# A change to a kernel

A Trainium2 kernel in raw Bass. Each change is traced through the code before it is run; then its result is given, and at the end why.

## The inputs

From the reference program:

~~~python
kernel_name = 'mk_early_fusion_d1_tok_img768_r4_8fd924'
~~~

The reference program's inputs, by name, type and shape:

~~~text
x: float32 [64, 96, 96, 3]
txt: float32 [64, 32, 192]
L0_tok_W: float32 [768, 192]
L0_tok_b: float32 [192]
L0_attn_Wq: float32 [192, 192]
L0_attn_Wk: float32 [192, 192]
L0_attn_Wv: float32 [192, 192]
L0_attn_Wo: float32 [192, 192]
L0_attn_proj: float32 [64, 16]
L0_ffn_in_weight: float32 [768, 192]
L0_ffn_in_bias: float32 [768]
L0_ffn_out_weight: float32 [768, 192]
~~~

## The kernel

This version passes the check below. Parts that the changes do not touch are left out, as marked.

~~~python
from contextlib import ExitStack
import numpy as np
import concourse.bass as bass
from concourse import mybir
from concourse.alu_op_type import AluOpType as ALU
F32 = mybir.dt.float32
F32R = mybir.dt.float32r
ACT = mybir.ActivationFunctionType
AX_X = mybir.AxisListType.X
P = 128
IMAGES, SIDE, CHANNELS, PATCH = 64, 96, 3, 16
GRID = SIDE // PATCH
PATCHES = GRID * GRID
TEXT = 32
SEQ = PATCHES + TEXT
DIM, HEADS = 192, 12
DH = DIM // HEADS
FEAT = 64
# ... lines 19 to 24 left out
REST = DIM - P
PAIRS = HEADS // 2
HALF = DIM // 2
VW = DH + 1
QUAD = 32
G = 4
GROUPS = IMAGES // G
GT = G * SEQ
# ... lines 33 to 36 left out
FT = 256
F_ITERS = IMAGES * SEQ // FT
def split_passes(hi0, lo0, hi1, lo1, x_hi0, x_lo0, x_st1):
    return [(hi0, x_hi0), (lo0, x_hi0), (hi0, x_lo0), (hi1, x_st1), (lo1, x_st1[0:REST])]
def ge(eng, semaphore, value):
    if not isinstance(value, int) or value > 0:
        eng.wait_ge(semaphore, value)
def embed_phase(nc, x_tiles, tok_w, tok_b, txt, tokens):
    with ExitStack() as ctx:
        def sb(name, shape, dt=F32):
            return ctx.enter_context(nc.sbuf_tensor(name, shape, dt))
        def sem(name):
            return ctx.enter_context(nc.semaphore(name))
# ... lines 50 to 57 left out
        acc = [ctx.enter_context(nc.psum_tensor(f"emb_acc{s}", [P, 512], F32)) for s in range(SUB)]
# ... lines 59 to 73 left out
        def _(sp):
            sp.dma_start(w_raw[:], tok_w.rearrange("(c p) n -> p c n", p=P)).then_inc(weights_in, 16)
            sp.dma_start(bias[:], tok_b.unsqueeze(0).to_broadcast([P, DIM])).then_inc(weights_in, 16)
# ... lines 77 to 79 left out
            sp.dma_start(tokens[:, PATCHES:SEQ, :], txt).then_inc(text_done, 16)
            sp.wait_ge(text_done, 16)
        @block.scalar
        def _(act):
            def emit(t):
                ge(act, all_loaded, 16 * t + 16)
                for s in range(SUB):
                    ge(act, mm_done[s], t)
                    nc.scalar.activation(x_hi[:, s], raw[:, t, :, s * P:(s + 1) * P],
                                         ACT.Copy).then_inc(hi_done[s], 1)
# ... lines 90 to 109 left out
        def _(pe):
            pe.wait_ge(w_split, 2)
            def emit(t):
                for s in range(SUB):
                    ge(pe, lo_done[s], t + 1)
                    ge(pe, out_done[s], t)
                    for c in range(KC):
                        for n, (x, w) in enumerate(((x_hi, w_hi), (x_hi, w_lo), (x_lo, w_hi))):
                            last = nc.tensor.matmul(acc[s][:, 0:DIM], x[:, s, c], w[:, c],
                                                    start=(c == 0 and n == 0), stop=(c == KC - 1 and n == 2))
                    last.then_inc(mm_done[s], 1)
# ... lines 121 to 132 left out
def attention_phase(nc, tokens, w_all, proj_t, mixed):
    with ExitStack() as ctx:
        def sb(name, shape, dt=F32):
            return ctx.enter_context(nc.sbuf_tensor(name, shape, dt))
        def ps(name, shape):
            return ctx.enter_context(nc.psum_tensor(name, shape, F32))
        def sem(name):
            return ctx.enter_context(nc.semaphore(name))
# ... lines 141 to 146 left out
        ident = sb("ident", [P, P])
        proj_raw = sb("proj_raw", [QUAD, P])
        proj_sc = sb("proj_sc", [QUAD, P])
        proj_st = sb("proj_st", [3 * QUAD, P], F32R)
        sel_raw = sb("sel_raw", [QUAD, HEADS // 2 * FEAT])
        sel = sb("sel", [P, HEADS * FEAT], F32R)
        diag_w = sb("diag_w", [HALF, QUAD])
        eps_tile = sb("eps_tile", [P, 1])
        pow_tile = sb("pow_tile", [SEQ, G])
        ln_eps = sb("ln_eps", [SEQ, G])
        h_in = sb("h_in", [SEQ, G, DIM])
        bn_st = sb("bn_st", [SEQ, G, 6])
        bn_mv = sb("bn_mv", [SEQ, G, 2])
        var_eps = sb("var_eps", [SEQ, G])
        rstd = sb("rstd", [SEQ, G])
        carrier = sb("carrier", [1, 1])
        xn = sb("xn", [SEQ, G, DIM])
        xt0 = sb("xt0", [P, 2, GT], F32R)
        xt1 = sb("xt1", [P, GT], F32R)
        qk_hi = sb("qk_hi", [HALF, 4, GT], F32R)
# ... lines 167 to 173 stand in the diff
        nb_q = sb("nb_q", [P, GT], F32R)
# ... lines 175 to 185 stand in the diff
        h_out = sb("h_out", [SEQ, G, DIM])
        tr = [ps("tr0", [P, 512]), ps("tr1", [P, 512])]
        pj = [ps("pj0", [P, 512]), ps("pj1", [P, 512])]
        wide = ps("wide", [P, 4, 512])
        const_in = sem("const_in")
        const_chain = sem("const_chain")
        const_w = sem("const_w")
        const_pool = sem("const_pool")
        h_loaded = sem("h_loaded")
        stats = sem("stats")
        moments = sem("moments")
        var_ready = sem("var_ready")
        rstd_ready = sem("rstd_ready")
        xn_ready = sem("xn_ready")
        x_transposed = sem("x_transposed")
        xt_hi = sem("xt_hi")
        xt_lo = sem("xt_lo")
        qk_mm = sem("qk_mm")
        qk_hi_ready = sem("qk_hi_ready")
        qk_sq_ready = sem("qk_sq_ready")
        qk_lo_ready = sem("qk_lo_ready")
        stacked = sem("stacked")
        v_mm = sem("v_mm")
        v_ready = sem("v_ready")
        dash_mm = sem("dash_mm")
        maxed = sem("maxed")
        diag_mm = sem("diag_mm")
        bounds_tr = sem("bounds_tr")
        stab_ready = sem("stab_ready")
        bound_k_ready = sem("bound_k_ready")
        nbk_hi = sem("nbk_hi")
        nbk_ready = sem("nbk_ready")
        nbq_hi = sem("nbq_hi")
        nbq_ready = sem("nbq_ready")
        fq_mm = sem("fq_mm")
        fk_mm = sem("fk_mm")
        qp_exp = sem("qp_exp")
        kp_exp = sem("kp_exp")
        qp_ready = sem("qp_ready")
        kp01_ready = sem("kp01_ready")
        kp23_ready = sem("kp23_ready")
# ... lines 227 to 234 stand in the diff
        res_loaded = sem("res_loaded")
        res_ready = sem("res_ready")
        h_stored = sem("h_stored")
        block = ctx.enter_context(nc.Block())
        def tok(b):
            return slice(b * SEQ, (b + 1) * SEQ)
        def passes(c0, c1, x0, x1, t):
            return split_passes(w0_hi[:, c0:c1], w0_lo[:, c0:c1], w1_hi[:, c0:c1], w1_lo[0:REST, c0:c1],
                                x0[:, 0, t], x0[:, 1, t], x1[:, t])
        LOOP_FROM, LOOP_TO = 3, GROUPS - 3
        def pipeline(eng, emit):
            def single(i):
                emit(i, i % 2, [0 <= i + d < GROUPS for d in (-2, -1, 0, 1, 2)])
            for i in range(LOOP_FROM):
                single(i)
            with eng.Fori(LOOP_FROM, LOOP_TO, 2) as i:
                emit(i, LOOP_FROM % 2, [True] * 5)
                emit(i + 1, (LOOP_FROM + 1) % 2, [True] * 5)
            for i in range(LOOP_TO, GROUPS + 2):
                single(i)
        @block.sync
        def _(sp):
            sp.dma_start(w0_raw[:], w_all[0:P, :]).then_inc(const_in, 16)
            sp.dma_start(w1_raw[0:REST], w_all[P:DIM, :]).then_inc(const_in, 16)
            sp.dma_start(w1_raw[REST:P], w_all[P:DIM, :]).then_inc(const_in, 16)
            sp.wait_ge(const_pool, 1)
            for r in range(2):
                sp.dma_start(proj_raw[r * DH:(r + 1) * DH, r * FEAT:(r + 1) * FEAT], proj_t).then_inc(const_in, 16)
# ... lines 263 to 269 left out
            def stack_up(g, par):
                ge(sp, fq_mm, PAIRS * (g - 1))
                ge(sp, qk_hi_ready, 4 * (g + 1))
                for j in range(3):
                    for row in (0, 2):
                        sp.dma_start(stack[par][row * QUAD:(row + 1) * QUAD, :, j].bitcast(F32),
                                     qk_hi[j * QUAD:(j + 1) * QUAD].bitcast(F32)).then_inc(stacked, 16)
                ge(sp, qk_lo_ready, 4 * (g + 1))
                for j in range(3):
                    sp.dma_start(stack[par][QUAD:2 * QUAD, :, j].bitcast(F32),
                                 qk_lo[j * QUAD:(j + 1) * QUAD].bitcast(F32)).then_inc(stacked, 16)
# ... lines 281 to 284 left out
            def emit(i, par, exists):
                prev2, prev, cur, nxt, nxt2 = exists
                if nxt2:
                    load(i + 2)
                if prev2:
# ... lines 290 to 292 left out
                    if prev:
                        load_residual(i - 1)
                if nxt:
                    stack_up(i + 1, 1 - par)
            pipeline(sp, emit)
            sp.wait_ge(h_stored, 16 * GROUPS)
        @block.gpsimd
        def _(pool):
            nc.gpsimd.memset(proj_raw[:], 0.0).then_inc(const_pool, 1)
            nc.gpsimd.memset(ident[:], 1.0).then_inc(const_chain, 1)
            nc.gpsimd.memset(sel_raw[:], -1.0).then_inc(const_chain, 1)
            nc.gpsimd.memset(diag_w[:], 0.5 * DH ** -0.5).then_inc(const_chain, 1)
# ... lines 305 to 307 left out
            nc.gpsimd.memset(v_aug[:], 1.0).then_inc(const_pool, 1)
            nc.gpsimd.memset(context[:], 0.0).then_inc(const_pool, 1)
# ... lines 310 to 312 left out
            nc.gpsimd.affine_select(out=ident[:], in_=ident[:], compare_op=ALU.is_equal, fill=0.0,
                                    base=0, pattern=[[-1, P]], channel_multiplier=1).then_inc(const_pool, 1)
            nc.gpsimd.affine_select(out=sel_raw[:], in_=sel_raw[:], compare_op=ALU.is_ge, fill=0.0,
                                    base=0, pattern=[[1, HEADS // 2 * FEAT]],
                                    channel_multiplier=-FEAT).then_inc(const_chain, 1)
            nc.gpsimd.affine_select(out=diag_w[:], in_=diag_w[:], compare_op=ALU.is_ge, fill=0.0,
                                    base=0, pattern=[[-DH, QUAD]], channel_multiplier=1).then_inc(const_chain, 1)
            pool.wait_ge(const_chain, 8)
            nc.gpsimd.affine_select(out=sel_raw[:], in_=sel_raw[:], compare_op=ALU.is_ge, fill=0.0,
                                    base=FEAT - 1, pattern=[[-1, HEADS // 2 * FEAT]],
                                    channel_multiplier=FEAT).then_inc(const_pool, 1)
            nc.gpsimd.affine_select(out=diag_w[:], in_=diag_w[:], compare_op=ALU.is_ge, fill=0.0,
                                    base=DH - 1, pattern=[[DH, QUAD]],
# ... lines 326 to 334 left out
            def emit(i, par, exists):
                prev2, prev, cur, nxt, nxt2 = exists
                if cur:
                    for b in (2, 3):
                        ge(pool, kp_exp, G * i + b + 1)
                        nc.gpsimd.tensor_tensor(kp[:, b], kp[:, b],
                                                eps_tile[0:SEQ].to_broadcast([SEQ, HEADS * FEAT]),
# ... lines 342 to 344 left out
                if cur:
                    for p in range(PAIRS):
                        ge(pool, qp_exp, PAIRS * i + p + 1)
                        nc.gpsimd.tensor_tensor(qp[:, p], qp[:, p], eps_tile[:].to_broadcast([P, GT]),
# ... lines 349 to 351 left out
        def _(act):
            def transposed_hi(g):
                ge(act, v_mm, G * g)
                ge(act, x_transposed, 2 * g + 1)
                nc.scalar.activation(xt0[:, 0], pj[1][:, 0:GT], ACT.Copy).then_inc(xt_hi, 1)
                ge(act, x_transposed, 2 * g + 2)
                nc.scalar.activation(xt1[0:REST], pj[0][0:REST, 0:GT], ACT.Copy).then_inc(xt_hi, 1)
            def qk_parts(g, par, chunks):
                if chunks[0] == 0:
                    ge(act, stacked, 16 * 9 * g)
                    ge(act, diag_mm, g - 1)
                for c in chunks:
                    ge(act, qk_mm, 4 * g + c + 1)
                    nc.scalar.activation(qk_hi[:, c], pj[c % 2][0:HALF, 0:GT],
                                         ACT.Copy).then_inc(qk_hi_ready, 1)
                    nc.scalar.activation(qk_sq[par][:, c], pj[c % 2][0:HALF, 0:GT],
                                         ACT.Square).then_inc(qk_sq_ready, 1)
            def exp_k(g):
                ge(act, ctx_mm, G * g)
                for b in range(G):
                    ge(act, fk_mm, G * g + b + 1)
                    w = 2 * ((b + 1) % 2)
                    nc.scalar.activation(kp[:, b].rearrange("p (a c) -> p a c", a=2),
                                         wide[0:SEQ, w:w + 2, 0:3 * P], ACT.Exp).then_inc(kp_exp, 1)
            def exp_q(g):
                ge(act, att_mm, G * g)
# ... lines 378 to 429 stand in the diff
            step = [0]
            def chained(ins):
                step[0] += 1
                ins.then_inc(const_w, 1)
                dve.wait_ge(const_w, step[0])
            dve.wait_ge(const_in, 16 * 5)
            chained(nc.vector.tensor_copy(w0_hi[:], w0_raw[:]))
            chained(nc.vector.tensor_copy(w1_hi[:], w1_raw[:]))
            chained(nc.vector.tensor_tensor(w0_lo[:], w0_raw[:], w0_hi[:].bitcast(F32), ALU.subtract))
            chained(nc.vector.tensor_tensor(w1_lo[:], w1_raw[:], w1_hi[:].bitcast(F32), ALU.subtract))
            chained(nc.vector.tensor_scalar(proj_sc[:], proj_raw[:], DH ** -0.25, None, ALU.mult))
            chained(nc.vector.tensor_copy(proj_st[0:QUAD], proj_sc[:]))
            chained(nc.vector.tensor_copy(proj_st[QUAD:2 * QUAD], proj_sc[:]))
            chained(nc.vector.tensor_tensor(proj_st[2 * QUAD:3 * QUAD], proj_sc[:],
                                            proj_st[0:QUAD].bitcast(F32), ALU.subtract))
            dve.wait_ge(const_pool, 8)
            for n in range(P // QUAD):
                half = (n % 2) * (HEADS // 2) * FEAT
                chained(nc.vector.tensor_copy(sel[n * QUAD:(n + 1) * QUAD, half:half + HEADS // 2 * FEAT],
# ... lines 449 to 457 left out
            def norm(g):
                ge(dve, rstd_ready, g + 1)
                ge(dve, x_transposed, 2 * g)
                for b in range(G):
                    nc.vector.tensor_scalar(xn[:, b], h_in[:, b], bn_mv[:, b, 0:1], rstd[:, b:b + 1],
                                            ALU.subtract, ALU.mult).then_inc(xn_ready, 1)
            def transposed_lo(g):
                ge(dve, xt_hi, 2 * g + 1)
                nc.vector.tensor_tensor(xt0[:, 1], pj[1][:, 0:GT], xt0[:, 0].bitcast(F32),
                                        ALU.subtract).then_inc(xt_lo, 1)
                ge(dve, xt_hi, 2 * g + 2)
                nc.vector.tensor_tensor(xt1[REST:P], pj[0][0:REST, 0:GT], xt1[0:REST].bitcast(F32),
                                        ALU.subtract).then_inc(xt_lo, 1)
            def qk_rests(g, chunks):
                for c in chunks:
                    ge(dve, qk_sq_ready, 4 * g + c + 1)
                    nc.vector.tensor_tensor(qk_lo[:, c], pj[c % 2][0:HALF, 0:GT],
                                            qk_hi[:, c].bitcast(F32), ALU.subtract).then_inc(qk_lo_ready, 1)
            def maxima(g, b):
                if b == 0:
                    ge(dve, bounds_tr, g)
                for t in range(2):
                    ge(dve, dash_mm, 8 * g + 2 * b + t + 1)
                    nc.vector.tensor_reduce(
                        bounds[:, b, 2 * t * QUAD:2 * (t + 1) * QUAD].rearrange(
                            "p (a h) -> p a h", a=2)[:, :, 0:HEADS // 2],
                        wide[0:SEQ, 2 * t:2 * t + 2, 0:3 * P].rearrange("p a (h m) -> p a h m", m=FEAT),
                        AX_X, ALU.max).then_inc(maxed, 1)
            def bound_of_k(g):
                ge(dve, bounds_tr, g + 1)
                ge(dve, bound_k_ready, g)
                nc.vector.tensor_reduce(stab_k[2 * QUAD:P],
                                        wide[2 * QUAD:P, 1, 0:GT].rearrange("p (b s) -> p b s", b=G),
# ... lines 491 to 493 left out
                nc.vector.tensor_tensor(bound_k[:],
                                        wide[2 * QUAD:P, 0, 0:GT].rearrange("p (b s) -> p b s", b=G),
                                        stab_k[2 * QUAD:P].unsqueeze(2).to_broadcast([FEAT, G, SEQ]),
                                        ALU.add).then_inc(bound_k_ready, 1)
                flat = bound_k[:].rearrange("p b s -> p (b s)")
                ge(dve, bound_k_ready, g + 1)
                ge(dve, fk_mm, G * g)
                nc.vector.tensor_copy(nb_k[0:FEAT], flat).then_inc(nbk_hi, 1)
                ge(dve, nbk_hi, g + 1)
                nc.vector.tensor_tensor(nb_k[FEAT:P], flat, nb_k[0:FEAT].bitcast(F32),
                                        ALU.subtract).then_inc(nbk_ready, 1)
            def bound_of_q(g):
                ge(dve, fq_mm, PAIRS * g)
                nc.vector.tensor_copy(nb_q[0:FEAT], wide[0:FEAT, 0, 0:GT]).then_inc(nbq_hi, 1)
                ge(dve, nbq_hi, g + 1)
                nc.vector.tensor_tensor(nb_q[FEAT:P], wide[0:FEAT, 0, 0:GT], nb_q[0:FEAT].bitcast(F32),
                                        ALU.subtract).then_inc(nbq_ready, 1)
            def add_eps(g):
                for b in range(2):
                    ge(dve, kp_exp, G * g + b + 1)
                    nc.vector.tensor_scalar(kp[:, b], kp[:, b], KERNEL_EPS, None, ALU.add).then_inc(kp01_ready, 1)
# ... lines 515 to 539 stand in the diff
                ge(dve, h_stored, 16 * g)
                for b in range(G):
                    ge(dve, wo_mm, G * g + b + 1)
                    nc.vector.tensor_tensor(h_out[:, b], wide[0:SEQ, b, 0:DIM], h_res[:, b],
                                            ALU.add).then_inc(res_ready, 1)
            take_moments(0)
            norm(0)
            transposed_lo(0)
            qk_rests(0, range(4))
# ... lines 549 to 559 stand in the diff
                    maxima(i, 1)
                    maxima(i, 2)
                if nxt:
                    transposed_lo(i + 1)
                if cur:
                    maxima(i, 3)
                if nxt:
                    qk_rests(i + 1, (0, 1))
                if cur:
                    bound_of_k(i)
                    bound_of_q(i)
                if nxt:
                    qk_rests(i + 1, (2, 3))
                if cur:
                    add_eps(i)
                if prev:
                    divide(i - 1)
                if nxt2:
                    take_moments(i + 2)
            pipeline(dve, emit)
        @block.tensor
        def _(pe):
            pe.wait_ge(const_w, 12)
            pe.wait_ge(const_pool, 8)
            def transpose_x(g):
                ge(pe, xn_ready, G * (g + 1))
                ge(pe, v_ready, G * g)
                for cols, out in ((slice(0, P), pj[1]), (slice(P, DIM), pj[0][0:REST])):
                    for b in range(G):
                        last = nc.tensor.transpose(out[:, tok(b)], xn[:, b, cols], ident[0:SEQ, 0:SEQ])
                    last.then_inc(x_transposed, 1)
            def project_qk(g, chunks):
                for c in chunks:
                    if c == 0:
                        ge(pe, xt_lo, 2 * (g + 1))
                    if c >= 2:
                        ge(pe, qk_lo_ready, 4 * g + c - 1)
                    ps5 = passes(c * HALF, (c + 1) * HALF, xt0, xt1, slice(0, GT))
                    for n, (w, x) in enumerate(ps5):
                        last = nc.tensor.matmul(pj[c % 2][0:HALF, 0:GT], w, x, start=(n == 0), stop=(n == 4))
                    last.then_inc(qk_mm, 1)
            def values(g, b):
                if b < 2:
                    ge(pe, qk_lo_ready, 4 * g + b + 3)
                else:
                    ge(pe, v_ready, G * g + b - 1)
                ps5 = passes(2 * DIM, 3 * DIM, xt0, xt1, tok(b))
                for n, (w, x) in enumerate(ps5):
                    last = nc.tensor.matmul(pj[b % 2][0:SEQ, 0:DIM], x, w, start=(n == 0), stop=(n == 4))
                last.then_inc(v_mm, 1)
            def context_of(g, b):
                if b < 2:
                    ge(pe, kp01_ready, 2 * g + b + 1)
                    if b == 0:
# ... lines 614 to 640 stand in the diff
                        ge(pe, maxed, 8 * g + 2 * (b - 1) + t + 1)
                    for p in range(PAIRS):
                        c, j = 2 * t + p // 3, p % 3
                        last = nc.tensor.matmul(wide[0:SEQ, c, j * P:(j + 1) * P],
                                                stack[par][:, c, j, tok(b)], proj_st[:], start=True, stop=True)
                    last.then_inc(dash_mm, 1)
            def diag_of(g, par):
                ge(pe, maxed, 8 * g + 7)
                for c in range(4):
                    last = nc.tensor.matmul(wide[c * QUAD:(c + 1) * QUAD, 0, 0:GT], diag_w[:], qk_sq[par][:, c],
                                            start=True, stop=(c >= 2), skip_group_check=True)
                last.then_inc(diag_mm, 1)
            def transpose_bounds(g):
                ge(pe, maxed, 8 * g + 8)
                for b in range(G):
                    nc.tensor.matmul(wide[0:2 * QUAD, 0, tok(b)], bounds[:, b, 0:2 * QUAD], ident[0:SEQ, 0:SEQ],
                                     start=False, stop=True, skip_group_check=True)
                    last = nc.tensor.matmul(wide[2 * QUAD:P, 1, tok(b)], bounds[:, b, 2 * QUAD:P],
                                            ident[0:SEQ, 0:SEQ], start=True, stop=True)
                last.then_inc(bounds_tr, 1)
            def output(g, b):
                if b == 0:
                    ge(pe, ot_lo, 2 * (g + 1))
                ps5 = passes(3 * DIM, 4 * DIM, ot0, ot1, tok(b))
                for n, (w, x) in enumerate(ps5):
                    last = nc.tensor.matmul(wide[0:SEQ, b, 0:DIM], x, w, start=(n == 0), stop=(n == 4))
                last.then_inc(wo_mm, 1)
            def features_k(g, par):
                for b in range(G):
# ... lines 670 to 676 left out
                    for a in range(2):
                        nc.tensor.matmul(wide[0:SEQ, w + a, 0:3 * P], nb_k[:, tok(b)],
                                         sel[:, a * 3 * P:(a + 1) * 3 * P], start=True, stop=False,
                                         skip_group_check=True)
                        for j in range(3):
                            last = nc.tensor.matmul(wide[0:SEQ, w + a, j * P:(j + 1) * P],
                                                    stack[par][:, 2 + a, j, tok(b)], proj_st[:],
                                                    start=False, stop=(j == 2), skip_group_check=True)
                    last.then_inc(fk_mm, 1)
            def features_q(g, par):
                for p in range(PAIRS):
                    if p in (0, 2):
                        ge(pe, kp_exp, G * g + 3 + p // 2)
                    if p >= 4:
                        ge(pe, qp_exp, PAIRS * g + p - 3)
                    out = wide[:, (p + 2) % 4, 0:GT]
                    nc.tensor.matmul(out, proj_st[:], stack[par][:, p // 3, p % 3], start=True, stop=False)
                    nc.tensor.matmul(out, sel[:, p * P:(p + 1) * P], nb_q[:], start=False,
                                     stop=True).then_inc(fq_mm, 1)
            transpose_x(0)
            project_qk(0, range(4))
            def emit(i, par, exists):
# ... lines 699 to 704 stand in the diff
                        if prev:
                            ge(pe, qp_exp, PAIRS * (i - 1) + b + 3)
                        output(i - 2, b)
                if cur:
                    values(i, 0)
                    values(i, 1)
                    ge(pe, stacked, 16 * 9 * (i + 1))
                    if prev2:
                        ge(pe, res_ready, G * (i - 1))
                    elif prev:
                        ge(pe, qp_exp, PAIRS * i)
                    dash(i, par, 0)
                for b in (2, 3):
                    if prev:
                        context_of(i - 1, b)
                    if cur:
                        values(i, b)
# ... lines 722 to 727 stand in the diff
                    dash(i, par, 3)
                if nxt:
                    project_qk(i + 1, (0, 1))
                if cur:
                    diag_of(i, par)
                    transpose_bounds(i)
# ... lines 734 to 740 stand in the diff
            pipeline(pe, emit)
def ffn_phase(nc, mixed, w1_t, b1, w2, out):
    TT = FT // P
    with ExitStack() as ctx:
        def sb(name, shape, dt=F32):
            return ctx.enter_context(nc.sbuf_tensor(name, shape, dt))
        def ps(name, shape):
            return ctx.enter_context(nc.psum_tensor(name, shape, F32))
        def sem(name):
            return ctx.enter_context(nc.semaphore(name))
        w1a_raw = sb("w1a_raw", [P, HID])
        w1b_raw = sb("w1b_raw", [P, HID])
        w1a_hi = sb("w1a_hi", [P, HID], F32R)
        w1a_lo = sb("w1a_lo", [P, HID], F32R)
        w1b_hi = sb("w1b_hi", [P, HID], F32R)
        w1b_lo = sb("w1b_lo", [P, HID], F32R)
        w2_raw = sb("w2_raw", [P, HC, DIM])
        w2_hi = sb("w2_hi", [P, HC, DIM], F32R)
        w2_lo = sb("w2_lo", [P, HC, DIM], F32R)
        b1_sb = sb("b1_sb", [P, HC])
        ident = sb("f_ident", [P, P])
# ... lines 762 to 777 left out
        tr = [ps("f_tr0", [P, 512]), ps("f_tr1", [P, 512])]
# ... lines 779 to 812 left out
        def _(sp):
# ... lines 814 to 819 left out
            sp.dma_start(w1b_raw[0:REST], w1_t[P:DIM, :]).then_inc(weights_in, 16)
            sp.dma_start(w1b_raw[REST:P], w1_t[P:DIM, :]).then_inc(weights_in, 16)
            sp.dma_start(b1_sb[:], b1).then_inc(weights_in, 16)
            sp.dma_start(w2_raw[:], w2.rearrange("(c p) n -> p c n", p=P)).then_inc(weights_in, 16)
            def emit(i, prev, cur, nxt):
                if nxt:
                    load(i + 1)
                if prev:
# ... lines 828 to 837 left out
        def _(pool):
            nc.gpsimd.memset(ident[:], 1.0).then_inc(const_chain, 1)
# ... lines 840 to 842 left out
            nc.gpsimd.affine_select(out=ident[:], in_=ident[:], compare_op=ALU.is_equal, fill=0.0,
                                    base=0, pattern=[[-1, P]], channel_multiplier=1).then_inc(const_pool, 1)
            def norm(g):
                ge(pool, moments, TT * (g + 1))
                ge(pool, xn_ready, TT * g)
                nc.gpsimd.tensor_tensor(var_eps[:], bn_mv[:, :, 1], ln_eps[:], ALU.add).then_inc(var_ready, 1)
                ge(pool, var_ready, g + 1)
                nc.gpsimd.tensor_tensor(rstd[:], var_eps[:], pow_tile[:], ALU.pow).then_inc(rstd_ready, 1)
            norm(0)
            def emit(i, prev, cur, nxt):
                if nxt:
                    norm(i + 1)
            pipeline(pool, emit)
        @block.scalar
        def _(act):
            def emit(i, prev, cur, nxt):
                if cur:
                    if not prev:
# ... lines 861 to 863 left out
                    nc.scalar.activation(xt0[:, 0], tr[0][:, 0:FT], ACT.Copy).then_inc(xt_hi, 1)
                    ge(act, x_transposed, 2 * i + 2)
                    nc.scalar.activation(xt1[0:REST], tr[1][0:REST, 0:FT], ACT.Copy).then_inc(xt_hi, 1)
                    for c in range(HC):
                        ge(act, up_mm, HC * i + c + 1)
                        ge(act, hid_lo_ready, HC * (i - 1) + c + 1 if prev else 0)
# ... lines 870 to 873 left out
        def _(dve):
# ... lines 875 to 882 left out
            def norm(g):
                ge(dve, h_loaded, 16 * (g + 1))
                for b in range(TT):
                    nc.vector.bn_stats(bn_st[:, b], h_in[:, 0, b]).then_inc(stats, 1)
                ge(dve, stats, TT * (g + 1))
                nc.vector.memset(carrier[:], 0.0)
                for b in range(TT):
                    nc.vector.bn_aggr(bn_mv[:, b], bn_st[:, b]).then_inc(moments, 1)
                ge(dve, rstd_ready, g + 1)
                ge(dve, x_transposed, 2 * g)
                for b in range(TT):
                    nc.vector.tensor_scalar(xn[:, b], h_in[:, 0, b], bn_mv[:, b, 0:1], rstd[:, b:b + 1],
                                            ALU.subtract, ALU.mult).then_inc(xn_ready, 1)
            norm(0)
            def emit(i, prev, cur, nxt):
                g = i - 1
                if cur:
                    ge(dve, xt_hi, 2 * i + 1)
                    nc.vector.tensor_tensor(xt0[:, 1], tr[0][:, 0:FT], xt0[:, 0].bitcast(F32),
                                            ALU.subtract).then_inc(xt_lo, 1)
                    ge(dve, xt_hi, 2 * i + 2)
                    nc.vector.tensor_tensor(xt1[REST:P], tr[1][0:REST, 0:FT], xt1[0:REST].bitcast(F32),
                                            ALU.subtract).then_inc(xt_lo, 1)
                    for c in range(HC):
                        ge(dve, gelu_done, HC * i + c + 1)
                        ge(dve, down_mm, HC * (i - 1) + c + 1 if prev else 0)
# ... lines 909 to 912 left out
                if nxt:
                    norm(i + 1)
                if prev:
# ... lines 916 to 923 left out
        def _(pe):
            pe.wait_ge(w_split, 6)
            pe.wait_ge(const_pool, 1)
            def emit(i, prev, cur, nxt):
                g = i - 1
                if cur:
                    ge(pe, xn_ready, TT * (i + 1))
                    for b in range(TT):
                        last = nc.tensor.transpose(tr[0][:, b * P:(b + 1) * P], xn[:, b, 0:P], ident[:])
                    last.then_inc(x_transposed, 1)
                    for b in range(TT):
                        last = nc.tensor.transpose(tr[1][0:REST, b * P:(b + 1) * P], xn[:, b, P:DIM], ident[:])
                    last.then_inc(x_transposed, 1)
                for c in range(HC):
                    if prev:
# ... lines 939 to 941 left out
                        for b in range(TT):
                            t = slice(b * P, (b + 1) * P)
                            for n, (x, w) in enumerate(((hid_hi, w2_hi), (hid_hi, w2_lo), (hid_lo, w2_hi))):
                                last = nc.tensor.matmul(down[b][:, 0:DIM], x[:, c, t], w[:, c],
                                                        start=(c == 0 and n == 0), stop=(c == HC - 1 and n == 2))
                        last.then_inc(down_mm, 1)
                    if cur:
# ... lines 949 to 952 left out
                        elif prev:
                            ge(pe, gelu_done, HC * i)
                        s = slice(c * P, (c + 1) * P)
                        ps5 = split_passes(w1a_hi[:, s], w1a_lo[:, s], w1b_hi[:, s], w1b_lo[0:REST, s],
                                           xt0[:, 0], xt0[:, 1], xt1[:])
                        for n, (w, x) in enumerate(ps5):
                            last = nc.tensor.matmul(up[c % 2][:, 0:FT], w, x, start=(n == 0), stop=(n == 4))
                        last.then_inc(up_mm, 1)
            pipeline(pe, emit)
def build_program(nc, x_tiles, txt, tok_w, tok_b, w_all, proj_t, w1_t, b1, w2, out):
    tokens = nc.dram_tensor("tokens", (IMAGES, SEQ, DIM), F32, kind="Internal").ap()
    mixed = nc.dram_tensor("mixed", (IMAGES, SEQ, DIM), F32, kind="Internal").ap()
# ... lines 965 to 967 left out
def kernel(**inputs):
# ... lines 969 to 989 left out
    out = nc.dram_tensor("out", (IMAGES, SEQ, DIM), F32, kind="ExternalOutput").ap()
# ... lines 991 to 993 left out
~~~

## The check

Each version is built for the chip and then run in the instruction-level simulator with its race detector on. The run must end, and the outputs must be finite and agree with the reference within bounds. A version can fail by a data race, a semaphore race, a deadlock, NaN or inf, wrong values, a read of memory that it has not written, or a refusal by the build. The simulator fills memory that was never written with NaN and refuses most reads of bytes that still belong to an earlier tile.

## Change 1, to the kernel above

~~~diff
--- before.py
+++ after.py
@@ -167,7 +167,7 @@
         qk_lo = sb("qk_lo", [HALF, 4, GT], F32R)
         qk_sq = [sb(f"qk_sq{s}", [HALF, 4, GT]) for s in range(2)]
         stack = [sb(f"stack{s}", [3 * QUAD, 4, 3, GT], F32R) for s in range(2)]
-        v_aug = sb("v_aug", [SEQ, G, PAIRS, 4, DH])
+        v_aug = sb("v_aug", [SEQ, G, HEADS, VW])
         bounds = sb("bounds", [SEQ, G, P])
         stab_k = sb("stab_k", [P, G])
         bound_k = sb("bound_k", [FEAT, G, SEQ])
@@ -175,11 +175,9 @@
         nb_k = sb("nb_k", [P, GT], F32R)
         qp = sb("qp", [P, PAIRS, GT])
         kp = sb("kp", [SEQ, G, HEADS * FEAT])
-        context = sb("context", [P, G, PAIRS, 2, 2, DH])
-        rec0 = sb("rec0", [P, GT])
-        rec1 = sb("rec1", [REST, GT])
-        attn0 = sb("attn0", [P, GT])
-        attn1 = sb("attn1", [REST, GT])
+        context = sb("context", [P, G, PAIRS, 2 * VW])
+        den = sb("den", [SEQ, G, HEADS])
+        attn = sb("attn", [SEQ, G, DIM])
         ot0 = sb("ot0", [P, 2, GT], F32R)
         ot1 = sb("ot1", [P, GT], F32R)
         h_res = sb("h_res", [SEQ, G, DIM])
@@ -227,8 +225,9 @@
         ctx_mm = sem("ctx_mm")
         ctx_ready = sem("ctx_ready")
         att_mm = sem("att_mm")
-        rec_ready = sem("rec_ready")
+        den_ready = sem("den_ready")
         attn_ready = sem("attn_ready")
+        o_transposed = sem("o_transposed")
         ot_hi = sem("ot_hi")
         ot_lo = sem("ot_lo")
         wo_mm = sem("wo_mm")
@@ -378,52 +377,49 @@
                 for p in range(PAIRS):
                     ge(act, fq_mm, PAIRS * g + p + 1)
                     nc.scalar.activation(qp[:, p], wide[:, (p + 2) % 4, 0:GT], ACT.Exp).then_inc(qp_exp, 1)
-            def copy_context(g, b):
-                if b == 0:
-                    ge(act, att_mm, G * (g - 1) + G)
-                ge(act, ctx_mm, G * g + b + 1)
+            def copy_context(g, n):
+                if n == 0:
+                    ge(act, att_mm, G * g)
+                ge(act, ctx_mm, G * g + 2 * n + 2)
                 for r in range(2):
-                    rows = slice(r * FEAT, (r + 1) * FEAT)
+                    rows, cols = slice(r * FEAT, (r + 1) * FEAT), slice(r * VW, (r + 1) * VW)
                     nc.scalar.activation(
-                        context[rows, b, :, :, r],
-                        tr[b % 2][rows, 0:PAIRS * 4 * DH].rearrange("p (q k r c) -> p q k r c", q=PAIRS,
-                                                                    k=2, r=2)[:, :, :, r],
+                        context[rows, 2 * n:2 * n + 2, :, cols],
+                        tr[n][rows, 0:2 * PAIRS * 2 * VW].rearrange(
+                            "p (b q c) -> p b q c", b=2, q=PAIRS)[:, :, :, cols],
                         ACT.Copy).then_inc(ctx_ready, 1)
             def copy_values(g, b):
                 ge(act, v_mm, G * g + b + 1)
                 ge(act, ctx_mm, G * (g - 1) + b + 1)
-                nc.scalar.activation(v_aug[:, b, :, 0:2],
-                                     pj[b % 2][0:SEQ, 0:DIM].rearrange("p (q r d) -> p q r d", q=PAIRS, r=2),
+                nc.scalar.activation(v_aug[:, b, :, 0:DH],
+                                     pj[b % 2][0:SEQ, 0:DIM].rearrange("p (h d) -> p h d", h=HEADS),
                                      ACT.Copy).then_inc(v_ready, 1)
             def output_hi(g):
-                ge(act, attn_ready, G * (g + 1))
                 ge(act, wo_mm, G * g)
-                nc.scalar.activation(ot0[:, 0], attn0[:], ACT.Copy).then_inc(ot_hi, 1)
-                nc.scalar.activation(ot1[0:REST], attn1[:], ACT.Copy).then_inc(ot_hi, 1)
+                ge(act, o_transposed, 2 * g + 1)
+                nc.scalar.activation(ot0[:, 0], pj[1][:, 0:GT], ACT.Copy).then_inc(ot_hi, 1)
+                ge(act, o_transposed, 2 * g + 2)
+                nc.scalar.activation(ot1[0:REST], pj[0][0:REST, 0:GT], ACT.Copy).then_inc(ot_hi, 1)
             transposed_hi(0)
             qk_parts(0, 0, range(4))
             act.wait_ge(const_pool, 8)
             def emit(i, par, exists):
                 prev2, prev, cur, nxt, nxt2 = exists
+                if prev2:
+                    output_hi(i - 2)
                 if prev:
                     copy_context(i - 1, 0)
+                if cur:
+                    for b in range(G):
+                        copy_values(i, b)
+                if prev:
                     copy_context(i - 1, 1)
-                if cur:
-                    copy_values(i, 0)
-                    copy_values(i, 1)
-                for b in (2, 3):
-                    if prev:
-                        copy_context(i - 1, b)
-                    if cur:
-                        copy_values(i, b)
                 if nxt:
                     transposed_hi(i + 1)
                     qk_parts(i + 1, 1 - par, range(4))
                 if cur:
                     exp_k(i)
                     exp_q(i)
-                if prev:
-                    output_hi(i - 1)
             pipeline(act, emit)
         @block.vector
         def _(dve):
@@ -515,25 +511,24 @@
             def divide(g):
                 ge(dve, att_mm, G * (g + 1))
                 ge(dve, attn_ready, G * g)
-                ge(dve, ot_lo, 2 * g)
-                w = 2 * SEQ
+                sums = [tr[n][0:SEQ, 0:2 * HEADS * VW].rearrange("p (b h c) -> p b h c", b=2, h=HEADS)
+                        for n in range(2)]
                 for n in range(2):
-                    t = slice(n * w, (n + 1) * w)
-                    nc.vector.reciprocal(rec0[:, t], tr[n][:, w:2 * w]).then_inc(rec_ready, 1)
-                    nc.vector.reciprocal(rec1[:, t], tr[n][REST:P, 2 * w:3 * w]).then_inc(rec_ready, 1)
-                for n in range(2):
-                    t = slice(n * w, (n + 1) * w)
-                    ge(dve, rec_ready, 4 * g + 2 * (n + 1))
-                    nc.vector.tensor_tensor(attn0[:, t], tr[n][:, 0:w], rec0[:, t], ALU.mult).then_inc(attn_ready, 1)
-                    nc.vector.tensor_tensor(attn1[:, t], tr[n][0:REST, 2 * w:3 * w], rec1[:, t],
+                    nc.vector.reciprocal(den[:, 2 * n:2 * n + 2], sums[n][:, :, :, DH]).then_inc(den_ready, 1)
+                ge(dve, o_transposed, 2 * g)
+                for n in range(G):
+                    ge(dve, den_ready, 2 * g + 1 + n // 2)
+                    nc.vector.tensor_tensor(attn[:, n].rearrange("p (h d) -> p h d", h=HEADS),
+                                            sums[n // 2][:, n % 2, :, 0:DH],
+                                            den[:, n].unsqueeze(2).to_broadcast([SEQ, HEADS, DH]),
                                             ALU.mult).then_inc(attn_ready, 1)
             def output_lo(g):
+                ge(dve, wo_mm, G * g)
                 ge(dve, ot_hi, 2 * g + 1)
-                ge(dve, wo_mm, G * g)
-                nc.vector.tensor_tensor(ot0[:, 1], attn0[:], ot0[:, 0].bitcast(F32),
+                nc.vector.tensor_tensor(ot0[:, 1], pj[1][:, 0:GT], ot0[:, 0].bitcast(F32),
                                         ALU.subtract).then_inc(ot_lo, 1)
                 ge(dve, ot_hi, 2 * g + 2)
-                nc.vector.tensor_tensor(ot1[REST:P], attn1[:], ot1[0:REST].bitcast(F32),
+                nc.vector.tensor_tensor(ot1[REST:P], pj[0][0:REST, 0:GT], ot1[0:REST].bitcast(F32),
                                         ALU.subtract).then_inc(ot_lo, 1)
             def residual(g):
                 ge(dve, res_loaded, 16 * (g + 1))
@@ -549,11 +544,10 @@
             take_moments(1)
             def emit(i, par, exists):
                 prev2, prev, cur, nxt, nxt2 = exists
+                if nxt:
+                    norm(i + 1)
                 if prev2:
                     output_lo(i - 2)
-                if nxt:
-                    norm(i + 1)
-                if prev2:
                     residual(i - 2)
                 if cur:
                     maxima(i, 0)
@@ -614,27 +608,28 @@
                         ge(pe, attn_ready, G * g)
                 else:
                     ge(pe, kp23_ready, 2 * g + b - 1)
-                    ge(pe, ctx_ready, 8 * g + 2 * (b - 1))
                 for p in range(PAIRS):
-                    last = nc.tensor.matmul(tr[b % 2][:, p * 4 * DH:(p + 1) * 4 * DH],
-                                            kp[:, b, p * P:(p + 1) * P],
-                                            v_aug[:, b, p].rearrange("p r d -> p (r d)"), start=True, stop=True)
+                    o = (b % 2) * PAIRS * 2 * VW + p * 2 * VW
+                    last = nc.tensor.matmul(
+                        tr[b // 2][:, o:o + 2 * VW], kp[:, b, p * P:(p + 1) * P],
+                        v_aug[:, b, 2 * p:2 * p + 2].rearrange("p h d -> p (h d)"), start=True, stop=True)
                 last.then_inc(ctx_mm, 1)
-            def attend(g, n):
-                if n == 0:
+            def attend(g, b):
+                if b == 0:
                     ge(pe, qp_ready, PAIRS * (g + 1))
-                ge(pe, ctx_ready, 8 * g + 2 * (3 + n))
-                w = 2 * SEQ
-                for b in (2 * n, 2 * n + 1):
-                    o = (b % 2) * SEQ
-                    for p in range(PAIRS):
-                        for k in range(2):
-                            row = p * QUAD if p < 4 else k * REST + (p - 4) * QUAD
-                            col = o + (k * w if p < 4 else 2 * w)
-                            last = nc.tensor.matmul(tr[n][row:row + QUAD, col:col + SEQ],
-                                                    context[:, b, p, k].rearrange("p r c -> p (r c)"),
-                                                    qp[:, p, tok(b)], start=True, stop=True)
-                    last.then_inc(att_mm, 1)
+                if b % 2 == 0:
+                    ge(pe, ctx_ready, 4 * g + b + 2)
+                for p in range(PAIRS):
+                    o = (b % 2) * PAIRS * 2 * VW + p * 2 * VW
+                    last = nc.tensor.matmul(tr[b // 2][0:SEQ, o:o + 2 * VW],
+                                            qp[:, p, tok(b)], context[:, b, p], start=True, stop=True)
+                last.then_inc(att_mm, 1)
+            def transpose_o(g):
+                ge(pe, attn_ready, G * (g + 1))
+                for cols, out in ((slice(0, P), pj[1]), (slice(P, DIM), pj[0][0:REST])):
+                    for b in range(G):
+                        last = nc.tensor.transpose(out[:, tok(b)], attn[:, b, cols], ident[0:SEQ, 0:SEQ])
+                    last.then_inc(o_transposed, 1)
             def dash(g, par, b):
                 for t in range(2):
                     if b:
@@ -699,6 +694,13 @@
                 prev2, prev, cur, nxt, nxt2 = exists
                 if prev:
                     context_of(i - 1, 0)
+                if prev2:
+                    if cur:
+                        ge(pe, qk_lo_ready, 4 * (i + 1))
+                    else:
+                        ge(pe, v_ready, G * GROUPS)
+                    transpose_o(i - 2)
+                if prev:
                     context_of(i - 1, 1)
                 if prev2:
                     for b in range(G):
@@ -722,6 +724,7 @@
                         dash(i, par, b - 1)
                 if prev:
                     attend(i - 1, 0)
+                    attend(i - 1, 1)
                 if nxt:
                     transpose_x(i + 1)
                 if cur:
@@ -734,7 +737,8 @@
                 if nxt:
                     project_qk(i + 1, (2, 3))
                 if prev:
-                    attend(i - 1, 1)
+                    attend(i - 1, 2)
+                    attend(i - 1, 3)
                 if cur:
                     features_k(i, par)
                     features_q(i, par)
~~~

### Trace

1. Hunks in order:
   - v_aug becomes [68,4,12,17]; context becomes [128,4,6,34]; rec0/rec1/attn0/attn1 give way to den [68,4,12] and attn [68,4,192].
   - rec_ready becomes den_ready; o_transposed is new.
   - ACT: copy_context takes a half n and reads bank tr[n]; copy_values changes layout; output_hi reads pj[1] and pj[0]; output_hi moves from i-1 at the end of a trip to i-2 at the start.
   - DVE: divide works token-major; output_lo reads pj; norm moves ahead of output_lo.
   - PE: context_of writes tr[b // 2]; attend takes b; transpose_o is new and writes pj[1], pj[0]; the calls are re-placed.

2. Shapes. SEQ=68, HEADS=12, PAIRS=6, DH=16, VW=17, GT=272, GROUPS=16. One image in tr takes 6*34=204 columns and two take 408, inside the 512 fp32 of a bank. The largest matmul offset is 204+170=374, ending at 408. The transposes into pj use 272 columns. Per partition the new buffers hold fewer bytes than the old: context and v_aug go from 1536 to 816 floats each, and 4*272 floats of rec/attn become 48+768. Space is no question.

3. Who writes each byte of the new layouts? `memset(v_aug[:], 1.0)` covers column 16 of every head, and copy_values writes only `0:DH`, so the ones column stays. `memset(context[:], 0.0)` covers the off-diagonal blocks. copy_context writes rows 0:64 cols 0:17 and rows 64:128 cols 17:34, so each pair remains block diagonal. ACT waits const_pool 8 before either copy.

4. Arithmetic. context_of(b,p): kp[68,128] stationary, v_aug[68,34] moving, out [128,34]. attend: qp[128,68] stationary, context[128,34] moving, out [68,34]. Head 2p sits in cols 0:17 with its sum at column 16. `"p (b h c)"` with h=12, c=17 matches offset (b%2)*204+p*34. Feature h*16+d equals the old row p*32+r*16+d, so the split at 128 and w_all's order still match. Every group here is one matmul with start and stop, so nothing accumulates over cleared bits.

5. Operand legality. Reciprocal reads PSUM [68,2,12] and writes SBUF. The multiply has one PSUM tensor input, with den in SBUF; attn, den and sums all start at partition 0. The copies have three free dimensions. transpose_o transposes fp32 attn [68,128] and [68,64] to 128 and 64 partitions. The Trainium skill's limit of one PSUM tensor input for VectorE is kept, also in output_lo (ot1[0:64] is SBUF, pj is PSUM).

6. Bank tr[0]. At g=0, context_of(0,0) and (0,1) raise ctx_mm to 2; copy_context(0,0) waits 2. It adds 2 to ctx_ready, and attend(0,0) waits `4 * g + b + 2` = 2. The other half waits ctx_mm 4, and attend(0,2) waits ctx_ready 4. At g=7 these are ctx_mm 30/32 and ctx_ready 30/32, with 4 increments per group. Was the removed `ge(pe, ctx_ready, 8*g+...)` needed? It guarded reuse of one bank by image b-2; now b=2,3 go to tr[1]. tr[1]'s previous reader is divide(g-1), and `ge(pe, attn_ready, G * g)` at b=0 covers all its multiplies, which themselves waited for den_ready. Closed.

7. Could PE and ACT meet in a bank? ACT copying tr[0] is concurrent with context_of(2) on tr[1]; ACT copying tr[1] may overlap attend(0), (1) on tr[0]. Different banks each time. divide reads both tr banks after att_mm 4(g+1), the final attend.

8. context overwritten early? copy_context(g,0) waits att_mm 4g, so every attend of g-1 has read it; n=1 follows on ACT. kp: exp_k waits ctx_mm 4g. v_aug: copy_values(g,b) waits ctx_mm 4(g-1)+b+1. qp: exp_q waits att_mm 4g, and attend(i-1,3) precedes features_k(i) on PE.

9. pj is the new shared resource. Trip i: transpose_o(i-2) follows `ge(pe, qk_lo_ready, 4 * (i + 1))`. At i=2 that is 12: qk_rests(0),(1),(2) are complete, and each subtraction waited for qk_sq_ready, so ACT has finished reading pj too. At i=16 cur is false and the wait is v_ready 64: all copy_values are done, and no projection of group 16 ran. At i=17 v_ready 64 is already met; is pj protected from transpose_o(14)'s readers? output(14,0) waited ot_lo 30, whose subtractions waited ot_hi 29 and 30, so both readers finished. Closed.

10. After transpose_o, values(i,0) writes pj[0]. PE first passes output(i-2,0) with `ge(pe, ot_lo, 2 * (g + 1))`, so both ot_hi copies and both subtractions are over. Inside the hand-over, ACT reads pj[1] at o_transposed 2g+1 while PE writes pj[0]; DVE reads pj[1] after ot_hi 2g+1 while ACT reads pj[0]; DVE takes pj[0] only after ot_hi 2g+2. No bank has two engines in it.

11. attn, den and ot. divide(g) writes attn after o_transposed 2g; den's reuse waits attn_ready 4g; den waits are 2g+1 for n=0,1 and 2g+2 for n=2,3. The removed `ge(dve, ot_lo, 2 * g)` protected attn0/attn1 from ACT and DVE readers; PE is now attn's only reader. ot0/ot1 are rewritten after wo_mm 4g on both engines, and output(g-1) had itself waited for ot_lo.

12. Is there a cycle? Trip i=2. PE: context_of(1,0) needs attn_ready 4, from divide(0) in DVE trip 1, which needs attend(0,3), PE trip 1. qk_lo_ready 12 comes from DVE trip 1. transpose_o(0) then frees ACT output_hi(0), then DVE output_lo(0). DVE's norm(3) ahead of it needs x_transposed 6 from PE trip 1 and moments taken in trip 1. Does ACT block itself? copy_context(1,0) needs context_of(1,1), after transpose_o(0), already served. copy_values(2,2) needs context_of(1,2) and values(2,2), which wait only kp23 and v_ready 9. The dash maxima on DVE follow residual(0), fed by output(0,b), before dash(2,0). attend(1,0) needs ctx_ready 6, available before transposed_hi(3). divide(1) waits o_transposed 2, met in this trip. No loop.

13. Ends. Trips 0 and 1 skip prev2, so no output_hi without transpose_o. Trip 16 runs both copy_context halves and divide(15); trip 17 runs transpose_o(15), output_hi(15), output_lo(15), residual(15). wide in trip 17: output(15) follows ot_lo 32, issued on DVE behind residual(14). Residual(15), however, changes none of that, and PE has no res_ready wait there. VectorE's queue is strict FIFO per the Trainium skill's TensorE page, and output_lo(15) also sits behind divide(15) there, so residual(14)'s reads lie several held operations back.

14. Forecast: the riskiest new access is transpose_o writing pj between the projections and the values; `qk_lo_ready, 4 * (i + 1)`, v_ready 64 and output's ot_lo wait enclose it. No fault was found in counts, layouts or order, so a pass is expected; the omitted store and constant lines leave a small remainder.

Verdict before the run: it passes the check (chance of passing: 90 in 100).

### Result

The version passed the check.

## Why change 1 passed

A near version was refused by the build:

~~~text
AssertionError: tensor_tensor: in0 and in1 cannot both be in PSUM; an instruction reads at most one non-scalar input from PSUM (copy one to SBUF first)
  line 246, in pipeline: single(i)
  line 244, in single: emit(i, i % 2, [0 <= i + d < GROUPS for d in (-2, -1, 0, 1, 2)])
  line 568, in emit: divide(i - 1)
  line 518, in divide: nc.vector.tensor_tensor(attn0[:, t], tr[n][:, 0:w], tr[n][:, w:2 * w],
~~~

From that version to this one (the hunks that bear on the fault; 9 others are left out):

~~~diff
--- before.py
+++ after.py
@@ -176,7 +176,7 @@
         qp = sb("qp", [P, PAIRS, GT])
         kp = sb("kp", [SEQ, G, HEADS * FEAT])
-        context = sb("context", [P, G, PAIRS, 2, 2, DH])
-        attn0 = sb("attn0", [P, GT])
-        attn1 = sb("attn1", [REST, GT])
+        context = sb("context", [P, G, PAIRS, 2 * VW])
+        den = sb("den", [SEQ, G, HEADS])
+        attn = sb("attn", [SEQ, G, DIM])
         ot0 = sb("ot0", [P, 2, GT], F32R)
         ot1 = sb("ot1", [P, GT], F32R)
@@ -226,5 +226,7 @@
         ctx_ready = sem("ctx_ready")
         att_mm = sem("att_mm")
+        den_ready = sem("den_ready")
         attn_ready = sem("attn_ready")
+        o_transposed = sem("o_transposed")
         ot_hi = sem("ot_hi")
         ot_lo = sem("ot_lo")
@@ -512,19 +511,23 @@
             def divide(g):
                 ge(dve, att_mm, G * (g + 1))
-                ge(dve, ot_lo, 2 * g)
-                w = 2 * SEQ
+                ge(dve, attn_ready, G * g)
+                sums = [tr[n][0:SEQ, 0:2 * HEADS * VW].rearrange("p (b h c) -> p b h c", b=2, h=HEADS)
+                        for n in range(2)]
                 for n in range(2):
-                    t = slice(n * w, (n + 1) * w)
-                    nc.vector.tensor_tensor(attn0[:, t], tr[n][:, 0:w], tr[n][:, w:2 * w],
-                                            ALU.divide).then_inc(attn_ready, 1)
-                    nc.vector.tensor_tensor(attn1[:, t], tr[n][0:REST, 2 * w:3 * w], tr[n][REST:P, 2 * w:3 * w],
-                                            ALU.divide).then_inc(attn_ready, 1)
+                    nc.vector.reciprocal(den[:, 2 * n:2 * n + 2], sums[n][:, :, :, DH]).then_inc(den_ready, 1)
+                ge(dve, o_transposed, 2 * g)
+                for n in range(G):
+                    ge(dve, den_ready, 2 * g + 1 + n // 2)
+                    nc.vector.tensor_tensor(attn[:, n].rearrange("p (h d) -> p h d", h=HEADS),
+                                            sums[n // 2][:, n % 2, :, 0:DH],
+                                            den[:, n].unsqueeze(2).to_broadcast([SEQ, HEADS, DH]),
+                                            ALU.mult).then_inc(attn_ready, 1)
             def output_lo(g):
+                ge(dve, wo_mm, G * g)
                 ge(dve, ot_hi, 2 * g + 1)
-                ge(dve, wo_mm, G * g)
-                nc.vector.tensor_tensor(ot0[:, 1], attn0[:], ot0[:, 0].bitcast(F32),
+                nc.vector.tensor_tensor(ot0[:, 1], pj[1][:, 0:GT], ot0[:, 0].bitcast(F32),
                                         ALU.subtract).then_inc(ot_lo, 1)
                 ge(dve, ot_hi, 2 * g + 2)
-                nc.vector.tensor_tensor(ot1[REST:P], attn1[:], ot1[0:REST].bitcast(F32),
+                nc.vector.tensor_tensor(ot1[REST:P], pj[0][0:REST, 0:GT], ot1[0:REST].bitcast(F32),
                                         ALU.subtract).then_inc(ot_lo, 1)
             def residual(g):
~~~

The rule comes from the builder's message: a `tensor_tensor` reads at most one non-scalar input from PSUM. The near version gave `ALU.divide` both `tr[n][:, 0:w]` and `tr[n][:, w:2 * w]`. The Trainium skill's PSUM page agrees on the limit and adds that on trn2 the second such input reads as zeros without an error; here the build refused first. In this version `nc.vector.reciprocal(den[:, 2 * n:2 * n + 2], sums[n][:, :, :, DH])` takes one PSUM input into SBUF. After `ge(dve, den_ready, 2 * g + 1 + n // 2)`, the multiply pairs PSUM `sums` with SBUF `den`. `output_lo` also keeps one: `pj` in PSUM, `ot0` or `ot1` in SBUF.

The ordering could most easily have broken at `transpose_o`, which borrows the two `pj` banks. `ge(pe, qk_lo_ready, 4 * (i + 1))` puts it after the last reads of the projections, and `ge(pe, v_ready, G * GROUPS)` after the last value copies. `ge(pe, ot_lo, 2 * (g + 1))` in `output` holds `values` back until ScalarE and VectorE have read the transposes. No run shows a version without those waits (not run).

The trace in hindsight. The forecast was right. Step 5 closes the operand rule that refused the near version; steps 9 and 10 close the `pj` hand-over. Step 5 is false in "The copies have three free dimensions": `copy_context` has three, `copy_values` two (heads and `0:DH`). Step 13 is false in "several held operations back": after `residual(14)` come only `divide(15)` and `output_lo(15)`. By the Trainium skill's held model only the last subtraction, whose output moves from partition 0 to `ot1[REST:P]`, is held. That one raises `ot_lo` to 32 and is issued behind `residual(14)` on VectorE, so PE's wait for 32 covers `residual(14)`, held or not, which closes the question of `wide`. The pass shows that the simulator accepts these orders; it settles nothing about the chip. Step 14 leaves its remainder to omitted lines.

To carry over. When a normalisation moves between PSUM layouts, count the PSUM tensor inputs of each VectorE instruction, and when a transpose borrows banks, find the wait after the banks' last readers and the wait before their next writer.
